# A change to a kernel

A Trainium2 kernel in raw Bass. Each change is traced through the code before it is run; then its result is given, and at the end why.

## The inputs

The reference program's inputs, by name, type and shape:

~~~text
x: float32 [8, 112, 256]
ctx_1024: float32 [8, 375, 256]
mask_1xSxS2_ik0: int32 [1, 112, 375]
mask_BxSxS2_ik1: int32 [8, 112, 375]
g_xattn: float32 [4]
g_ffn: float32 [4]
L0_xattn_qkv_w: float32 [768, 256]
L0_xattn_qkv_b: float32 [768]
L0_xattn_sa_out_w: float32 [256, 256]
L0_xattn_sa_out_b: float32 [256]
L0_xattn_in_proj_w: float32 [768, 256]
L0_xattn_in_proj_b: float32 [768]
L0_xattn_mha_out_w: float32 [256, 256]
L0_xattn_mha_out_b: float32 [256]
L0_xattn_lin1_w: float32 [1024, 256]
L0_xattn_lin1_b: float32 [1024]
L0_xattn_lin2_w: float32 [256, 1024]
L0_xattn_lin2_b: float32 [256]
L0_xattn_ln1_g: float32 [256]
L0_xattn_ln1_b: float32 [256]
L0_xattn_ln2_g: float32 [256]
L0_xattn_ln2_b: float32 [256]
L0_xattn_ln3_g: float32 [256]
L0_xattn_ln3_b: float32 [256]
L0_ffn_W_r: float32 [256, 256]
L0_ffn_W_k: float32 [256, 256]
L0_ffn_W_v: float32 [256, 256]
L0_ffn_mu_r: float32 [256]
L0_ffn_mu_k: float32 [256]
L1_xattn_Wq: float32 [256, 128]
L1_xattn_bq: float32 [128]
L1_xattn_Wk: float32 [256, 128]
L1_xattn_bk: float32 [128]
L1_xattn_Wv: float32 [256, 128]
L1_xattn_bv: float32 [128]
L1_xattn_Wo: float32 [128, 256]
L1_xattn_bo: float32 [256]
L1_ffn_gate_w: float32 [16, 256]
L1_ffn_Wg: float32 [16, 512, 256]
L1_ffn_Wu: float32 [16, 512, 256]
L1_ffn_Wd: float32 [16, 256, 512]
L1_ffn_Ws_g: float32 [512, 256]
L1_ffn_Ws_u: float32 [512, 256]
L1_ffn_Ws_d: float32 [256, 512]
L2_xattn_Wq: float32 [256, 256]
L2_xattn_bq: float32 [256]
L2_xattn_Wk: float32 [256, 256]
L2_xattn_bk: float32 [256]
L2_xattn_Wv: float32 [256, 256]
L2_xattn_bv: float32 [256]
L2_xattn_Wo: float32 [256, 256]
L2_xattn_bo: float32 [256]
L2_ffn_ln1_w: float32 [2, 256]
L2_ffn_ln1_b: float32 [2, 256]
L2_ffn_ln2_w: float32 [2, 256]
L2_ffn_ln2_b: float32 [2, 256]
L2_ffn_wq: float32 [2, 256, 256]
L2_ffn_wk: float32 [2, 256, 256]
L2_ffn_wv: float32 [2, 256, 256]
L2_ffn_wo: float32 [2, 256, 256]
L2_ffn_bq: float32 [2, 256]
L2_ffn_bk: float32 [2, 256]
L2_ffn_bv: float32 [2, 256]
L2_ffn_bo: float32 [2, 256]
L2_ffn_gate_w: float32 [2, 256, 8]
L2_ffn_gate_b: float32 [2, 8]
L2_ffn_e_w1: float32 [2, 8, 256, 1024]
L2_ffn_e_b1: float32 [2, 8, 1024]
L2_ffn_e_w2: float32 [2, 8, 1024, 256]
L2_ffn_e_b2: float32 [2, 8, 256]
L3_xattn_w_q: float32 [256, 1024]
L3_xattn_w_k: float32 [256, 1024]
L3_xattn_w_v: float32 [256, 1024]
L3_xattn_w_o: float32 [1024, 256]
L3_ffn_w_gate: float32 [1024, 256]
L3_ffn_w_up: float32 [1024, 256]
L3_ffn_w_down: float32 [256, 1024]
~~~

## The kernel

This version passes the check below. Parts that the changes do not touch are left out, as marked.

~~~python
from contextlib import ExitStack
import numpy as np
import concourse.bass as bass
from concourse import mybir
F32 = mybir.dt.float32
BF16 = mybir.dt.bfloat16
I32 = mybir.dt.int32
U32 = mybir.dt.uint32
ALU = mybir.AluOpType
ACT = mybir.ActivationFunctionType
AX_X = mybir.AxisListType.X
B, T, C = 8, 112, 256
S2 = 375
P = 128
KC = C // P
LANES = 4
ITERS = B // LANES
# ... lines 18 to 21 left out
KEY_TILES, KEY_W = 3, S2 // 3
# ... lines 23 to 26 left out
E2, FF = 8, 1024
# ... lines 28 to 43 left out
        self.sem, self.base, self.times, self.lanes = sem, base, times, lanes
    def at(self, it, r=0, j=0):
        return self.sem, it * (self.times * self.lanes) + (self.base + r * self.lanes + j + 1)
# ... lines 47 to 56 left out
        sem, base = known[name]
# ... lines 58 to 61 left out
    def __init__(self, tiles, heads, d, keys, key_tiles, wq, wk, wv, bq=None, bk=None, bv=None,
                 mask=None, guard=False, masked=None, by_parity=None, q_rows=None, turned=None):
        self.tiles, self.heads, self.d, self.keys, self.key_tiles = tiles, heads, d, keys, key_tiles
# ... lines 65 to 69 left out
        self.group = 2 if self.whole_pairs else 1
# ... lines 71 to 85 left out
def flamingo(nc, A, out):
    ctx = ExitStack()
    with ctx:
# ... lines 89 to 95 left out
        psum = ctx.enter_context(nc.psum_tensor("psum", [P, 8, 512], F32))
        bank = [psum[:, i, :] for i in range(8)]
        bank_s, bank_t = bank[0:4], bank[4:8]
        bank_bf = [b.bitcast(BF16) for b in bank]
# ... lines 100 to 104 left out
        gates = sb("tanh_gates", [P, 8])
# ... lines 106 to 112 left out
        x_sums = sb("x_bn_sums", [T, LANES, 6])
# ... lines 114 to 144 left out
        stream = sb("stream", [P, 8192])
        LB = 4864
        arena = sb("arena", [P, LANES * LB])
        at = {"n": 0}
# ... lines 149 to 153 left out
        def three(ap, k):
            return ap.rearrange("p (k n) -> p k n", k=k)
# ... lines 156 to 164 left out
        w_o3 = three(cut(region0, 2048), 8)
# ... lines 166 to 181 left out
        xn, xa, y, xT, cT, qT, kT, V, E, PT, spread, wide, ga, accs, split, E_odd = ([] for _ in range(16))
# ... lines 183 to 212 left out
        OT = [three(w[:, 0:8 * T], 8) for w in wide]
        lanes = arena[:, :].rearrange("p (j w) -> p j w", j=LANES)
        PT_all = lanes[:, :, off["p"]:off["p"] + 4 * T]
        PT_odd = [lanes[:, :, off["w"] + 2 * T:off["w"] + 5 * T],
                  stream[:, 24 * P:24 * P + LANES * 3 * T].rearrange("p (j w) -> p j w", j=LANES)]
        inv_all, OT_all = lanes[:, :, off["n"]:off["n"] + T], lanes[:, :, off["w"]:off["w"] + 8 * T]
        V_keys = [three(stream[:, j * 6 * P:(j + 1) * 6 * P], 2) for j in range(LANES)]
        V_rows = [three(w[:, 768:1024], 2) for w in wide]
        sig_rows = [k[0:T, 0:C] for k in kT]
        first_rows = [stream[0:T, j * C:(j + 1) * C] for j in range(LANES)]
        sv_T = three(stream[:, 7168:7680], 4)
        made = three(stream[0:T, 6144:6912], 3)
        def pair_of(h, start, n):
            return lanes[:, 2 * h:2 * h + 2, start:start + n]
        qx = [a[:, 0:128].bitcast(BF16) for a in xa]
        xqT = [three(a[:, 0, :].bitcast(BF16), 2) for a in xT]
# ... lines 229 to 242 stand in the diff
        acc_pairs = [[lanes[0:T, 2 * h:2 * h + 2, off["w"] + 256 + it * C:off["w"] + 256 + (it + 1) * C]
                      for h in range(2)] for it in range(ITERS)]
        h2w = [three(arena[:, j * LB + off["c"]:j * LB + off["c"] + 2 * KC * T], 2) for j in range(LANES)]
        n = off["c"] + 72
# ... lines 247 to 250 left out
        before = arena[0:T, LB + n:LB + n + T]
# ... lines 252 to 312 left out
        a3 = Attention(8, 2, 64, S2, KEY_TILES, w_q3, w_k3, w_v3, mask=no_mask, masked=twice, turned=turned_stream)
        one = ("rstd_ready", "veps_ready")
        use = {k: n * ITERS for n, k in enumerate(("l0x", "l0f", "l1x", "rt", "l2x", "f0", "l3x", "l3f"))}
        s_xst, s_xvar, s_xveps, s_xrstd = (make(n) for n in ("x_summed", "x_var_ready", "x_veps_ready", "x_rstd_ready"))
# ... lines 317 to 333 left out
        for l in range(2):
            p_f.append(phase(ITERS, one + gate_steps + ("ids_ready", "cw_turned", "cwT_ready", "g_step", "hmean_sum", "hmean_ready"), **norm_counts(3 - l, 2 - 2 * l), turned=2, xT_ready=2,
                             proj_out=1, acc_kept=1, hmean_sum=l, hmean_ready=l, ids_ready=l, g_out=1, g_val=1,
                             g_maxed=1, g_step=5 + l, cw_turned=1, cwT_ready=1, cw_spread=1, b2_out=1, acc_ready=1,
                             **{n: 1 for n in gate_steps}, **attn_counts(af[l])))
        p_m.append(phase(MAX_TURNS, lanes=1, tok_turned=TOK_SLOTS, tok_xT=TOK_SLOTS, tok_h_out=2 * TOK_SLOTS,
                         tok_gelu=2 * TOK_SLOTS, tok_y_out=TOK_SLOTS, tok_y_kept=TOK_SLOTS))
        p_m.append(phase(ITERS, lanes=1, gu_out=2 * SEQ_ITEMS, e_gelu=2 * SEQ_ITEMS,
                         e_out=SEQ_ITEMS, added=SEQ_ITEMS))
# ... lines 343 to 349 stand in the diff
        (s_const, s_wl0, s_wl1, s_wl3, s_rows2, s_wf1, s_raw3, s_x, s_set, s_half,
         s_rpe, s_ract, s_topstep, s_sel, s_selTk,
         s_fold, s_folded, s_stored, s_rows_in, s_abs, s_wsum, s_wmean, s_tern, s_gadd, s_out) = (make(n) for n in (
# ... lines 353 to 371 left out
        def wait_first(eng, sem, value):
            eng.wait_ge(sem, value)
            eng.nop(nofuse=True)
        def x_stats(v, u, group, ready=None):
# ... lines 376 to 382 stand in the diff
            turn_of = bass.ds(group * LANES, LANES)
            wait_first(v, s_xvar, u * LANES + LANES)
            v.tensor_copy(x_mean[:, turn_of], x_mv[:, :, 0])
            v.tensor_scalar(x_veps[:, turn_of], x_mv[:, :, 1], EPS, None, ALU.add).then_inc(s_xveps, 1)
        def x_rstds(g, u, group):
            turn_of = bass.ds(group * LANES, LANES)
            wait_first(g, s_xveps, u + 1)
            g.tensor_tensor(x_rstd[:, turn_of], x_veps[:, turn_of], minus_half[0:T, :], ALU.pow).then_inc(s_xrstd, 1)
        def x_norm(v, k, p, it, dst):
            wait_first(v, s_xrstd, it + (use[k] + 1))
            for j in range(LANES):
                b = it * LANES + j
                v.tensor_scalar(dst(j), x_at(it, j), x_mean[:, bass.ds(b, 1)], x_rstd[:, bass.ds(b, 1)],
# ... lines 396 to 398 left out
        def norm_stats(v, p, it, r, src, ready=None):
            for h in range(2):
                for j in range(2 * h, 2 * h + 2):
                    if ready is not None:
                        wait_first(v, *ready(j))
                    v.bn_stats(stats[:, j, :], src(j)).then_inc(p["stats_done"].sem, 1)
# ... lines 405 to 407 left out
        def norm_rstd(g, p, it, r):
            for h in range(2):
                wait_first(g, *p["var_ready"].at(it, r, 2 * h + 1))
                of = slice(2 * h, 2 * h + 2)
                g.tensor_scalar(veps[:, of], mv[:, of, 1], EPS, None, ALU.add).then_inc(p["veps_ready"].sem, 1)
# ... lines 413 to 420 left out
        def keep_busy(pe, to, n):
            for _ in range(n):
                pe.matmul(to[:, 0:P], ident[:, :], ident[:, :], start=True, stop=True)
        def turn(pe, p, it, r, rn, src, idle=0, free=None):
            keep_busy(pe, bank_t[3], idle)
            for j in range(LANES):
                if free is not None and free(j) is not None:
                    pe.wait_ge(*free(j))
# ... lines 429 to 464 left out
        def keys_ahead(pe, a, p, it, js, keys_ready, keys_out):
            for j in js:
                pe.wait_ge(*keys_ready(it, j))
                if j >= 2:
                    pe.wait_ge(*p["k_ready"].at(it, 0, j - 2))
                matmuls(pe, keys_bank(j)[:, 0:a.keys], [(a.wk[:, c, 0:P], cT[j][:, c, :]) for c in range(KC)])\
                    .then_inc(keys_out.sem, 1)
        def keep_keys_ahead(act, a, p, it, js, keys_out):
            for j in js:
                act.wait_ge(*keys_out.at(0, j))
                if a.bk is None:
                    last = act.copy(kT[j][:, 0:a.keys], keys_bank(j)[:, 0:a.keys])
                else:
# ... lines 478 to 484 stand in the diff
                    if free is not None:
                        pe.wait_ge(*free(j))
                    pe.wait_ge(*p["xT_ready"].at(it, rx, j))
                    if keys_ready is not None:
                        pe.wait_ge(*keys_ready(it, j))
                else:
                    pe.wait_ge(*p["rowmin_ready"].at(it, m * a.steps - 1, j))
                k = keys_of(j)
                if m or j >= ahead:
                    matmuls(pe, bank_s[j][:, 0:a.keys], [(a.wk[:, c, f], k[:, c, :]) for c in range(KC)])
                matmuls(pe, bank_s[j][:, Q_AT:Q_AT + T], [(a.wq[:, c, f], xT[j][:, c, :]) for c in range(KC)])\
# ... lines 496 to 506 left out
            def scores_of(r):
                m, s = r // a.steps, r % a.steps
                for j in range(LANES):
# ... lines 510 to 514 left out
                    else:
                        pe.wait_ge(*p["rowmin_ready"].at(it, r - 1, j))
# ... lines 517 to 523 left out
            def turn_probs(r):
# ... lines 525 to 528 left out
                else:
                    pe.wait_ge(*p["v_ready"].at(it, m, LANES - 1))
                    if m:
                        pe.wait_ge(*p["rinv_T"].at(it, m - 1))
# ... lines 533 to 539 left out
            def outputs_of(r):
                m, s = r // a.steps, r % a.steps
                if s == 0:
                    if m:
                        pe.wait_ge(*p["o_T"].at(it, m - 1))
# ... lines 545 to 572 left out
            for m in range(a.tiles):
                for s in range(a.steps):
# ... lines 575 to 583 left out
                    more = m + 1 < a.tiles
                    if more:
# ... lines 586 to 590 left out
                    if more:
                        keys_queries(m + 1, 2)
                        keys_queries(m + 1, 3)
                    if not more and onto is not None:
# ... lines 595 to 600 stand in the diff
                        scores_of(r + 1)
                        values_of(m + 1, 1)
                    turn_sums(m)
                    if not more and onto is not None:
                        for j in range(2, LANES):
                            pe.wait_ge(*p["rowmin_ready"].at(it, r, j))
                            onto(j)
# ... lines 608 to 614 stand in the diff
                    v.wait_ge(*p["kq_out"].at(it, m, j))
                    for e in range(2):
                        v.tensor_scalar(split[j][:, e, :], bank_s[j][:, 0:T], col(a.bk, m), parity[:, e:e + 1],
                                        ALU.add, ALU.mult)
                elif m == 0 and j < ahead:
# ... lines 620 to 622 left out
                if b is None:
                    last = v.tensor_scalar(qT[j][:, 0, :], ps, -a.scale, None, ALU.mult)
                elif a.paired and not a.whole_pairs:
                    for e in range(2):
                        last = v.tensor_scalar(split[j][:, e, :], ps, b, a.q_rows[:, e:e + 1], ALU.add, ALU.mult)
# ... lines 628 to 640 left out
            def mask_and_min(r):
                if r >= 2:
                    wait_first(v, *p["probs_turned"].at(it, r - 2))
                for j in range(LANES):
# ... lines 645 to 650 left out
                    last.then_inc(p["rowmin_ready"].sem, 1)
# ... lines 652 to 669 left out
            def scale_heads(m):
                v.wait_ge(*p["probs_used"].at(it, (m + 1) * a.steps - 1))
                v.wait_ge(*p["rinv_T"].at(it, m))
                v.tensor_tensor(OT_all[:, :, m * T:(m + 1) * T], three(outs[:, 0:LANES * T], LANES), inv_all,
                                ALU.mult).then_inc(p["o_T"].sem, 1)
# ... lines 675 to 680 left out
            for m in range(a.tiles):
                for s in range(a.steps):
# ... lines 683 to 685 left out
                    if s + 1 < a.steps:
                        mask_and_min(r + 1)
                        if between is not None and r in between:
                            between[r]()
                        continue
                    more = m + 1 < a.tiles
                    if more:
# ... lines 693 to 695 left out
                    keep_rest(r)
                    if more:
                        keep_q(m + 1, 2)
                        keep_q(m + 1, 3)
# ... lines 700 to 705 stand in the diff
                        keep_v(m + 1, 3)
        def attend_scalar(act, a, p, it, ahead=0):
            def keep_k(m, j):
                if a.whole_pairs:
                    return
                act.wait_ge(*p["kq_out"].at(it, m, j))
                if a.bk is None:
                    last = act.copy(kT[j][:, 0:a.keys], bank_s[j][:, 0:a.keys])
                else:
                    last = act.activation(kT[j][:, 0:a.keys], bank_s[j][:, 0:a.keys], ACT.Identity,
                                          bias=col(a.bk, m))
                last.then_inc(p["k_ready"].sem, 1)
            def exps(r, j):
                act.wait_ge(*p["rowmin_ready"].at(it, r, j))
# ... lines 720 to 736 left out
            def keep_sums(m):
                act.wait_ge(*p["rinv_out"].at(it, m))
                act.copy(inv_all, three(turned_inv[:, 0:LANES * T], LANES)).then_inc(p["rinv_T"].sem, 1)
            for j in range(ahead, LANES):
                keep_k(0, j)
            for m in range(a.tiles):
# ... lines 743 to 752 left out
                more = m + 1 < a.tiles
# ... lines 754 to 761 left out
        def attend_gpsimd(g, a, p, it, between=None):
            for m in range(a.tiles):
# ... lines 764 to 771 left out
                if between is not None and m in between:
                    between[m]()
# ... lines 774 to 778 left out
        def add_on(pe, j, row_of, residual=False, more=None):
            pe.matmul(bank_s[j][0:T, 0:C], ident[0:T, 0:T], row_of, start=True, stop=False)
            if residual:
                for c in range(KC):
# ... lines 783 to 794 stand in the diff
            return X[:, it * LANES + j, :]
        def add_gated(v, p, it, src, gate, ready):
            for j in range(LANES):
                v.wait_ge(*ready(j))
                v.scalar_tensor_tensor(x_at(it, j), src(j), gates[0:T, gate:gate + 1], x_at(it, j), ALU.mult,
                                       ALU.add).then_inc(p["x_added"].sem, 1)
# ... lines 801 to 833 left out
        def ctx_ready(which):
            return lambda it, j: (s_ctx[j], it * 16 + (ctx_turn[which] * ITERS * 16 + 16))
# ... lines 836 to 842 left out
        def _(sp):
# ... lines 844 to 916 left out
            for it in range(ITERS):
                for j in range(LANES):
                    context("l2", it, j, p_l2x["v_out"].at(0, a2.tiles - 1, j) if it else None)
                    if it:
                        sp.wait_ge(*p_l2x["rowmin_ready"].at(0, a2.tiles * a2.steps - 1, j))
# ... lines 922 to 972 left out
                context("l3", 1, j, p_l3x["v_out"].at(0, a3.tiles - 1, j))
            for it in range(ITERS):
                for j in range(LANES):
                    sp.wait_ge(*p_l3f["x_added"].at(it, 0, j))
# ... lines 977 to 980 left out
        def _(g):
# ... lines 982 to 996 left out
            for it in range(ITERS):
# ... lines 998 to 1001 left out
                for n, name in enumerate(("ln3_g", "ln3_b")):
                    g.tensor_scalar(made[:, n, :], row(name), gates[0:T, 0:1], None, ALU.mult)                        .then_inc(p["rows_made"].sem, 1)
                g.tensor_tensor(made[:, 2, :], row("ln2_b"), row("lin2_b"), ALU.add).then_inc(p["rows_made"].sem, 1)
                g.wait_ge(*p["rows_made"].at(it, 2))
                for j in range(LANES):
                    g.tensor_tensor(x_at(it, j), x_at(it, j), made[:, 1, :], ALU.add).then_inc(p["x_shifted"].sem, 1)
# ... lines 1008 to 1012 left out
                for j in range(LANES):
                    g.wait_ge(*p["residual"].at(it, 0, j))
                    g.tensor_tensor(xa[j], xa[j], made[:, 2, :], ALU.add).then_inc(p["residual"].sem, 1)
# ... lines 1016 to 1021 left out
            def rstds_twice(group):
                of, n = slice(group * LANES, (group + 1) * LANES), 3 + 5 * group
                a, b = tiny[:, 15, :], tiny[:, 18, :]
                g.wait_ge(s_xrstd, use["f0"] + group + 1)
# ... lines 1026 to 1029 left out
                g.tensor_scalar(a, b, EPS, None, ALU.add).then_inc(s_half, 1)
# ... lines 1031 to 1275 left out
                act.activation(ga[u % 4], gate_bank[u % 3][0:T, :], ACT.Relu).then_inc(p["g_relu"].sem, 1)
# ... lines 1277 to 1288 left out
        def _(pe):
# ... lines 1290 to 1336 left out
                    last.then_inc(p["proj_out"].sem, 1)
# ... lines 1338 to 1349 left out
                project_out(pe, p, it, 1, w_o0, lambda j: p["o_T"].at(it, a0.tiles - 1), onto=True)
# ... lines 1351 to 1390 left out
                project_out(pe, p, it, 0, w_o1, lambda j: p["o_T"].at(it, a1.tiles - 1), onto=True)
            pe.wait_ge(s_wl1, 16 * 13)
            p = p_rt
            for it in range(ITERS):
# ... lines 1395 to 1400 left out
                for j in range(LANES):
                    if it == 0:
                        pe.wait_ge(*p_l1x["x_added"].at(ITERS - 1, 0, j))
# ... lines 1404 to 1482 left out
                project_out(pe, p, it, 0, w_o2, lambda j: p["o_T"].at(it, a2.tiles - 1), onto=True)
# ... lines 1484 to 1536 left out
            for l in range(2):
                p, first, at_norm = p_f[l], (xn, y), f_norms(l)
# ... lines 1539 to 1547 left out
                    project_out(pe, p, it, 0, w_f[l][3], lambda j: p["o_T"].at(it, af[l].tiles - 1), onto=True)
# ... lines 1549 to 1636 left out
                pe.wait_ge(s_half, 3)
                pe.matmul(bank[5][:, 0:3], one_col[:, 0:1].broadcast_to([P, P]), wabs[:, 0, :], start=True,
                          stop=True).then_inc(s_wsum, 1)
                pe.wait_ge(s_wmean, 1)
# ... lines 1641 to 1651 stand in the diff
            for it in range(ITERS):
                p = p_l3x
                if it:
                    keys_ahead(pe, a3, p, it, range(2), ctx_ready("l3"), keys_l3[0])
# ... lines 1656 to 1665 stand in the diff
                if h == 0:
# ... lines 1667 to 1674 stand in the diff
                last.then_inc(p["g_u_out"].sem, 1)
# ... lines 1676 to 1715 stand in the diff
                turn_hidden(1, j)
                if j:
                    down_of(1, j - 1)
            down_of(1, LANES - 1)
        @block.vector
        def _(v):
            v.wait_ge(s_x, 16 * 4)
            x_stats(v, use["l0x"], 0)
            v.tensor_reduce(parity[:, :], col("head_rows", 0, 8).rearrange("p (n k) -> p k n", k=2), AX_X, ALU.add)\
                .then_inc(s_set, 1)
            x_norm(v, "l0x", p_l0x, 0, lambda j: xn[j])
            v.tensor_copy(ident_bf[:, :], ident[:, :]).then_inc(p_x["x_added"].sem, LANES)
            v.tensor_scalar(omu[:, :], col("mu_r", 0, 4), -1.0, 1.0, ALU.mult, ALU.add).then_inc(s_set, 1)
# ... lines 1729 to 1743 left out
            for it in range(ITERS):
# ... lines 1745 to 1764 left out
                def sums_of(h):
                    for j in range(2 * h, 2 * h + 2):
                        v.wait_ge(*p["proj_out"].at(it, 2, j))
                        v.wait_ge(*p["residual"].at(it, 1, j))
                        v.tensor_tensor(y[j], bank_s[j][0:T, 0:C], xa[j], ALU.add).then_inc(p["summed"].sem, 1)
                        wait_first(v, *p["summed"].at(it, 0, j))
                        v.bn_stats(stats[:, j, :], y[j]).then_inc(p["stats_done"].sem, 1)
# ... lines 1772 to 1779 left out
                def added_of(h):
                    v.wait_ge(*p["rstd_ready"].at(it, 4 + h))
                    for j in range(2 * h, 2 * h + 2):
                        v.wait_ge(*p["normed"].at(it, 4 if it == ITERS - 1 else 3, j))
                        v.wait_ge(*p["x_shifted"].at(it, 0, j))
                        v.scalar_tensor_tensor(x_at(it, j), y[j], rstd[:, j:j + 1], x_at(it, j), ALU.mult,
                                               ALU.add).then_inc(p["x_added"].sem, 1)
# ... lines 1787 to 1801 left out
            def gate_values(it):
                for j in range(LANES):
                    v.wait_ge(*p_l0f["proj_out"].at(it, 0, j))
                    v.wait_ge(*p_l0f["sig"].at(it, 0, j))
                    v.tensor_tensor(xa[j], sig_rows[j], bank_s[j][0:T, 0:C], ALU.mult).then_inc(p_l0f["gated"].sem, 1)
# ... lines 1807 to 1822 left out
            for it in range(ITERS):
# ... lines 1824 to 1828 left out
                if it == ITERS - 1:
                    v.wait_ge(*p["o_T"].at(it, a1.tiles - 1))
# ... lines 1831 to 1876 left out
            for i in range(B // 2):
# ... lines 1878 to 1880 left out
                for s in range(2):
                    b = 2 * i + s
                    v.wait_ge(*p_sh["e_out"].at(i, 0, s))
                    v.scalar_tensor_tensor(X[:, b, :], bank[3 * s + 2][0:T, 0:C], gates[0:T, 5:6], X[:, b, :],
                                           ALU.mult, ALU.add).then_inc(p_sh["added"].sem, 1)
# ... lines 1886 to 1896 left out
            for it in range(ITERS):
# ... lines 1898 to 1907 left out
                if it == ITERS - 1:
                    v.wait_ge(*p["o_T"].at(it, a2.tiles - 1))
# ... lines 1910 to 1934 left out
            def gates_second(p, l, it):
# ... lines 1936 to 1946 left out
                v.tensor_scalar(tiny[:, 2, :], tiny[:, 1, :], 1.0, None, ALU.add).then_inc(p["g_step"].sem, 1)
# ... lines 1948 to 1963 left out
            def add_tokens(it, j):
                v.wait_ge(s_yg[j], TOP2 * (it + 1) * 16)
                for k in range(TOP2):
                    if k:
                        v.wait_ge(s_tokadd, it * SEQ_ITEMS + TOP2 * j + 1)
                    v.scalar_tensor_tensor(accs[j][:, it, :], tok_got[:, it, j, k, :], cw[:, it * LANES + j, k:k + 1],
                                           accs[j][:, it, :], ALU.mult, ALU.add).then_inc(s_tokadd, 1)
            def acc(it):
                return lambda j: accs[j][:, it, :]
            def norm_of_tokens(p, it, add=False):
                for h in range(2):
                    for j in range(2 * h, 2 * h + 2):
# ... lines 1976 to 1978 left out
                        v.bn_stats(stats[:, j, :], accs[j][:, it, :]).then_inc(p["stats_done"].sem, 1)
# ... lines 1980 to 2001 left out
            def add_pair(n):
# ... lines 2003 to 2008 left out
                v.scalar_tensor_tensor(dst, bank[4 + n % 2][0:T, 0:C], cw[:, it * LANES + j, k:k + 1], dst,
                                       ALU.mult, ALU.add).then_inc(p_m[1]["added"].sem, 1)
            def add_l2_ffn(it):
                for j in range(LANES):
                    b = it * LANES + j
                    v.wait_ge(*p_m[1]["added"].at(0, TOP2 * b + 1))
                    v.scalar_tensor_tensor(X[:, b, :], accs[j][:, it, :], gates[0:T, 6:7], X[:, b, :], ALU.mult,
                                           ALU.add).then_inc(s_gadd, 1)
            v.wait_ge(*end["l2x"])
            for l in range(2):
                p = p_f[l]
                v.wait_ge(s_rows2, 16 if l == 0 else 32)
                lanes_of = range(LANES)
# ... lines 2022 to 2055 left out
                v.tensor_reduce(used, fill, AX_X, ALU.add).then_inc(s_route, 1)
# ... lines 2057 to 2066 left out
                v.tensor_reduce(idf[:, n:n + 1], held[:, n, 0:MAX_TURNS], AX_X, ALU.add).then_inc(s_tid, 1)
                v.wait_ge(s_route, 6)
                v.tensor_reduce(placef, place, AX_X, ALU.add).then_inc(s_route, 1)
# ... lines 2070 to 2099 left out
                v.tensor_scalar(wabs[:, 1, :], bank[5][:, 0:3], 1.0 / (C * FF), EPS, ALU.mult, ALU.max).then_inc(s_wmean, 1)
                v.wait_ge(s_wmean, 1)
                v.reciprocal(wabs[:, 2, :], wabs[:, 1, :]).then_inc(s_wmean, 1)
                v.tensor_tensor(ffn_out_scale[:, :], wabs[:, 1, 2:3], gates[:, 7:8], ALU.mult).then_inc(s_wmean, 1)
# ... lines 2104 to 2108 left out
            def normalize_x(it):
                x_norm(v, "l3f", p_l3f, it, lambda j: x_rows[it][j])
            def largest_x(it):
                for j in range(LANES):
                    v.wait_ge(*p_l3f["normed"].at(it, 0, j))
# ... lines 2114 to 2120 stand in the diff
                v.reciprocal(t[:, 2, :], t[:, 1, :]).then_inc(done.sem, 1)
                v.tensor_tensor(t[:, 6, :], t[:, 1, :], t[:, 1, :], ALU.mult).then_inc(done.sem, 1)
                v.wait_ge(*done.at(0, first + 1))
                v.tensor_scalar(t[:, 3, :], t[:, 2, :], 127.0, None, ALU.mult).then_inc(done.sem, 1)
                v.wait_ge(*done.at(0, first + 2))
# ... lines 2126 to 2132 stand in the diff
            def quantize_x(it):
                for j in range(LANES):
                    v.wait_ge(*p_l3f["rows_step"].at(0, 0, X_ROUND_AT[it] + j))
                    if it:
                        v.wait_ge(*p_l3f["turned"].at(0, 0, j))
                    v.tensor_scalar(qx[j], x_steps[it][j], ROUND, 127.0, ALU.subtract, ALU.min)\
                        .then_inc(p_l3f["quantized"].sem, 1)
# ... lines 2140 to 2146 stand in the diff
                v.wait_ge(*p_l3f["g_sq"].at(0, 0, u))
                v.tensor_tensor(h_rows[it][j][:, h * 512:(h + 1) * 512], ga[u % 4], up_bank[u % 3][0:T, :], ALU.mult)\
                    .then_inc(p_l3f["h_part"].sem, 1)
            def largest_hidden(it, j):
                v.wait_ge(*p_l3f["h_part"].at(0, 0, it * UNITS + 2 * j + 1))
# ... lines 2152 to 2159 stand in the diff
                v.tensor_scalar(t[:, 10, :], t[:, 9, :], EPS, None, ALU.max).then_inc(done.sem, 1)
                v.wait_ge(*done.at(0, first + 1))
                v.reciprocal(t[:, 11, :], t[:, 10, :]).then_inc(done.sem, 1)
                v.tensor_scalar(t[:, 13, :], t[:, 10, :], 1.0 / 127.0, ffn_out_scale[0:T, 0:1], ALU.mult, ALU.mult)\
                    .then_inc(done.sem, 1)
                v.wait_ge(*done.at(0, first + 2))
                v.scalar_tensor_tensor(t[:, 12, :], t[:, 11, :], 127.0, t[:, 7, :], ALU.mult, ALU.mult)\
# ... lines 2167 to 2173 stand in the diff
                v.wait_ge(*p_l3f["rounded"].at(0, it, j))
                if it:
                    v.wait_ge(*p_l3f["q2_turned"].at(0, 0, j))
                v.tensor_scalar(hq[j], h_rows[it][j], ROUND, 127.0, ALU.subtract, ALU.min)\
                    .then_inc(p_l3f["quantized"].sem, 1)
            def keep_hidden(it, j):
                v.wait_ge(*p_l3f["q2_turned"].at(it, 0, j))
                if it:
                    v.wait_ge(*p_l3f["proj_out"].at(0, 0, j))
                v.tensor_scalar(hqT[j], three(turn_bank[:, 0:8 * T], 8), -128.0, None, ALU.max)\
                    .then_inc(p_l3f["q2T_ready"].sem, 1)
            def add_ffn(it, j):
                v.wait_ge(*p_l3f["proj_out"].at(it, 0, j))
                v.scalar_tensor_tensor(x_at(it, j), down_bank[0:T, 0:C], tinies[it][:, 13, j:j + 1], x_at(it, j), ALU.mult,
                                       ALU.add).then_inc(p_l3f["x_added"].sem, 1)
            v.wait_ge(s_gadd, B)
            for it in range(ITERS):
                p = p_l3x
                if it:
                    x_norm(v, "l3x", p, it, lambda j: xn[j])
# ... lines 2194 to 2247 stand in the diff
            quantize_hidden(1, LANES - 1)
            for j in lanes_of:
                keep_hidden(1, j)
                if j:
                    add_ffn(1, j - 1)
            add_ffn(1, LANES - 1)
def _lay_out(i):
# ... lines 2255 to 2266 left out
    group, expert, e8 = np.arange(P) // E2, np.arange(P) % E2, np.arange(E2)
# ... lines 2268 to 2331 left out
~~~

## The check

Each version is built for the chip and then run in the instruction-level simulator with its race detector on. The run must end, and the outputs must be finite and agree with the reference within bounds. A version can fail by a data race, a semaphore race, a deadlock, NaN or inf, wrong values, a read of memory that it has not written, or a refusal by the build. The simulator fills memory that was never written with NaN and refuses most reads of bytes that still belong to an earlier tile. The race detector takes semaphore waits and drains, with what follows from them, as order. Queue order serves between TensorE's matmuls and transposes, except in the row-tile case below; on another engine it does not order a compute instruction's write after an earlier compute instruction's read, whatever the distance. It also counts as data races, when nothing orders them, two engines on one PSUM bank and 32-partition quadrant, reads included; two matmuls from different row tiles of one tiling mode into one bank and quadrant; and two Pool instructions in which different Q7 cores both read or both write the same 16 partitions, the cores being counted from each operand's start partition. A wait on an engine's compute instruction covers its earlier compute instructions. Most reads of SBUF or PSUM bytes last written under another tensor's name are refused, padding included.

## Change 1, to the kernel above

~~~diff
--- before.py
+++ after.py
@@ -229,14 +229,16 @@
         hq = [a[0:T, :, :].rearrange("p k s -> p (k s)")[:, 0:512].bitcast(BF16) for a in cT]
         hqT = [three(stream[:, j * 4 * T:(j + 1) * 4 * T].bitcast(BF16), 8) for j in range(LANES)]
         n = 16 * T
-        h_rows = [[w[0:T, :] for w in wide], [stream[0:T, n + j * FF:n + (j + 1) * FF] for j in range(LANES)]]
+        h_rows = [[stream[0:T, n + j * FF:n + (j + 1) * FF] for j in range(LANES)], [w[0:T, :] for w in wide]]
         n += LANES * FF
         x_rows = [[stream[0:T, n + j * 2 * C:n + j * 2 * C + C] for j in range(LANES)], xn]
         x_steps = [[stream[0:T, n + j * 2 * C + C:n + (j + 1) * 2 * C] for j in range(LANES)], y]
         assert n + LANES * 2 * C <= 8192
         assert off["w"] + 1024 + 20 * LANES <= LB
         tinies = [tiny, three(arena[0:T, off["w"] + 1024:off["w"] + 1024 + 20 * LANES], 20)]
-        gate_bank, up_bank, turn_bank, down_bank = [bank[5], bank[0], bank[2]], [bank[6], bank[1], bank[3]], bank_bf[4], bank[7]
+        gate_bank, up_bank = [bank[0], bank[5], bank[2]], [bank[1], bank[6], bank[3]]
+        x_turn_bank, turn_bank, down_bank = [bank_bf[3], bank_bf[4]], bank_bf[4], bank[7]
+        proj3_bank = [bank[7], bank[0], bank[2], bank[3]]
         gate_rows = [[arena[0:E2, j * LB + at_:j * LB + at_ + T] for j in range(LANES)]
                      for at_ in (off["s"], off["c"] + 520)]
         gate_rows_all = [lanes[0:E2, :, at_:at_ + T] for at_ in (off["s"], off["c"] + 520)]
@@ -343,7 +345,8 @@
         p_l3x = phase(ITERS, one, **norm_counts(1), turned=1, xT_ready=1, proj_out=1, x_added=1,
                       **attn_counts(a3))
         UNITS = 2 * LANES
-        X_MAX_AT, X_ROUND_AT, H_MAX_AT = (0, 10), (4, 15), ((8, 9, 14, 19), (20, 21, 22, 23))
+        X_MAX_AT, X_ROUND_AT, H_MAX_AT = (0, 12), (4, 16), ((8, 9, 10, 11), (20, 21, 22, 23))
+        X_TINY_AT, H_TINY_AT, X_QUANT_AT, H_QUANT_AT = (0, 10), (5, 15), (0, 2), (1, 3)
         p_l3f = phase(ITERS, one + ("tiny_done",), normed=1, rows_step=3, tiny_done=10, rounded=1,
                       quantized=2, turned=1, xq_ready=1, g_u_out=2, g_relu=2, g_sq=2, h_part=2,
                       q2_turned=1, q2T_ready=1, proj_out=1, x_added=1)
@@ -376,7 +379,11 @@
             for j in range(LANES):
                 if ready is not None:
                     wait_first(v, *ready(j))
-                v.bn_stats(x_sums[:, j, :], x_at(group, j)).then_inc(s_xst, 1)
+                x_sums_of(v, group, j)
+            x_means(v, u, group)
+        def x_sums_of(v, group, j):
+            v.bn_stats(x_sums[:, j, :], x_at(group, j)).then_inc(s_xst, 1)
+        def x_means(v, u, group):
             for j in range(LANES):
                 wait_first(v, s_xst, u * LANES + (j + 1))
                 v.bn_aggr(x_mv[:, j, :], x_sums[:, j, :]).then_inc(s_xvar, 1)
@@ -478,7 +485,7 @@
                     last = act.activation(kT[j][:, 0:a.keys], keys_bank(j)[:, 0:a.keys], ACT.Identity,
                                           bias=col(a.bk, 0))
                 last.then_inc(p["k_ready"].sem, 1)
-        def attend_tensor(pe, a, p, it, rx, keys_of, keys_ready, onto=None, free=None, ahead=0):
+        def attend_tensor(pe, a, p, it, rx, keys_of, keys_ready, onto=None, free=None, ahead=0, last_step=None):
             def keys_queries(m, j):
                 f = slice(m * P, (m + 1) * P)
                 if m == 0:
@@ -595,6 +602,9 @@
                         for j in range(2):
                             pe.wait_ge(*p["rowmin_ready"].at(it, r, j))
                             onto(j)
+                    if not more and last_step is not None:
+                        pe.wait_ge(*p["rowmin_ready"].at(it, r, LANES - 1))
+                        last_step()
                     outputs_of(r)
                     if more:
                         values_of(m + 1, 0)
@@ -608,7 +618,7 @@
                     if more:
                         values_of(m + 1, 2)
                         values_of(m + 1, 3)
-        def attend_vector(v, a, p, it, between=None, ahead=0):
+        def attend_vector(v, a, p, it, between=None, ahead=0, last_step=None):
             def keep_q(m, j):
                 ps, b = bank_s[j][:, Q_AT:Q_AT + T], None if a.bq is None else col(a.bq, m)
                 if a.whole_pairs:
@@ -700,6 +710,8 @@
                         keep_v(m + 1, 0)
                         mask_and_min(r + 1)
                         keep_v(m + 1, 1)
+                    if not more and last_step is not None:
+                        last_step()
                     scale_heads(m)
                     if more:
                         keep_v(m + 1, 2)
@@ -783,12 +795,12 @@
                     pe.matmul(bank_s[j][0:T, c * P:(c + 1) * P], xT[j][:, c, :], ident[:, :], start=False, stop=False)
             if more is not None:
                 pe.matmul(bank_s[j][0:T, 0:C], ident[0:T, 0:T], more, start=False, stop=False)
-        def project_out(pe, p, it, r, w, ready, onto=False, stop=True):
-            for j in range(LANES):
+        def project_out(pe, p, it, r, w, ready, onto=False, stop=True, lanes_of=range(LANES), to=bank_s):
+            for j in lanes_of:
                 pe.wait_ge(*ready(j))
                 n = w.shape[1]
                 for c in range(n):
-                    last = pe.matmul(bank_s[j][0:T, 0:C], OT[j][:, c, :], w[:, c, :], start=(c == 0 and not onto),
+                    last = pe.matmul(to[j][0:T, 0:C], OT[j][:, c, :], w[:, c, :], start=(c == 0 and not onto),
                                      stop=(stop and c == n - 1))
                 last.then_inc(p["proj_out"].sem, 1)
         def x_at(it, j):
@@ -1641,11 +1653,11 @@
             def turn_quantized(it):
                 p = p_l3f
                 if it:
-                    pe.wait_ge(*p["xq_ready"].at(0, 0, LANES - 1))
-                for j in range(LANES):
-                    pe.wait_ge(*p["quantized"].at(0, it, j))
+                    pe.wait_ge(*p["q2T_ready"].at(0, 0, LANES - 1))
+                for j in range(LANES):
+                    pe.wait_ge(*p["quantized"].at(0, X_QUANT_AT[it], j))
                     for c in range(KC):
-                        last = pe.transpose(turn_bank[:, (j * KC + c) * T:(j * KC + c + 1) * T],
+                        last = pe.transpose(x_turn_bank[it][:, (j * KC + c) * T:(j * KC + c + 1) * T],
                                             qx[j][:, c * P:(c + 1) * P], ident_bf[0:T, 0:T])
                     last.then_inc(p["turned"].sem, 1)
             pe.wait_ge(s_wl3, 112)
@@ -1656,10 +1668,10 @@
                 turn(pe, p, it, 0, 0, xn if it else [a[:, 0, :] for a in accs], 0,
                      (lambda j: p["k_ready"].at(it, 0, 1) if j == 2 else None) if it
                      else lambda j: p_m[1]["added"].at(0, ITERS * SEQ_ITEMS - 2 + min(j, 1)))
-                attend_tensor(pe, a3, p, it, 0, lambda j: cT[j], ctx_ready("l3"), ahead=2 if it else 0)
-                if it:
-                    turn_quantized(0)
-                project_out(pe, p, it, 0, w_o3, lambda j: p["o_T"].at(it, a3.tiles - 1))
+                attend_tensor(pe, a3, p, it, 0, lambda j: cT[j], ctx_ready("l3"), ahead=2 if it else 0,
+                              last_step=(lambda: turn_quantized(0)) if it else None)
+                if it == 0:
+                    project_out(pe, p, it, 0, w_o3, lambda j: p["o_T"].at(it, a3.tiles - 1))
             p = p_l3f
             def gate_up_of(u):
                 it, j, h = u // UNITS, u % UNITS // 2, u % 2
@@ -1667,8 +1679,10 @@
                     pe.wait_ge(*p["xq_ready"].at(it, 0, j))
                 if u >= 3:
                     pe.wait_ge(*p["h_part"].at(0, 0, u - 3))
-                elif u:
-                    pe.wait_ge(*p_l3x["x_added"].at(ITERS - 1, 0, 2 * u - 1))
+                elif u == 2:
+                    pe.wait_ge(*p["xq_ready"].at(0, 0, LANES - 1))
+                elif u == 1:
+                    pe.wait_ge(*p_l3x["rinv_T"].at(ITERS - 1, a3.tiles - 1))
                 for dst, w in ((gate_bank[u % 3], w_tg), (up_bank[u % 3], w_tu)):
                     last = matmuls(pe, dst[0:T, :], [(xqT[j][:, c, :], w[:, c, h * 512:(h + 1) * 512])
                                                      for c in range(KC)])
@@ -1676,40 +1690,43 @@
             def turn_hidden(it, j):
                 if j:
                     pe.wait_ge(*p["q2T_ready"].at(it, 0, j - 1))
-                else:
-                    pe.wait_ge(*(p["q2T_ready"].at(0, 0, LANES - 1) if it else p["xq_ready"].at(1, 0, LANES - 1)))
-                pe.wait_ge(*p["quantized"].at(0, 2 + it, j))
+                elif it:
+                    pe.wait_ge(*p["xq_ready"].at(1, 0, LANES - 1))
+                pe.wait_ge(*p["quantized"].at(0, H_QUANT_AT[it], j))
                 for c in range(8):
                     last = pe.transpose(turn_bank[:, c * T:(c + 1) * T], hq[j][:, c * P:(c + 1) * P],
                                         ident_bf[0:T, 0:T])
                 last.then_inc(p["q2_turned"].sem, 1)
             def down_of(it, j):
-                if it or j:
-                    pe.wait_ge(*p["x_added"].at(it, 0, j - 1))
+                pe.wait_ge(*p["x_added"].at(it, 0, j - 1))
                 pe.wait_ge(*p["q2T_ready"].at(it, 0, j))
                 matmuls(pe, down_bank[0:T, 0:C], [(hqT[j][:, c, :], w_td[:, c, :]) for c in range(8)])\
                     .then_inc(p["proj_out"].sem, 1)
+            def projection(j):
+                if j:
+                    pe.wait_ge(*p["h_part"].at(0, 0, UNITS - 2 if j == 1 else UNITS - 3))
+                project_out(pe, p_l3x, ITERS - 1, 0, w_o3, lambda n: p_l3x["o_T"].at(ITERS - 1, a3.tiles - 1),
+                            lanes_of=(j,), to=proj3_bank)
             pe.wait_ge(s_tern, 9)
             for u in range(UNITS):
                 gate_up_of(u)
-            pe.wait_ge(*p["xq_ready"].at(0, 0, LANES - 1))
-            keep_busy(pe, bank[4], 20)
+            projection(0)
+            projection(1)
+            turn_hidden(0, 0)
+            projection(2)
+            turn_hidden(0, 1)
+            projection(3)
+            down_of(0, 0)
+            turn_hidden(0, 2)
+            down_of(0, 1)
+            turn_hidden(0, 3)
+            down_of(0, 2)
+            down_of(0, 3)
+            pe.wait_ge(*p["h_part"].at(0, 0, UNITS - 1))
+            keep_busy(pe, bank[5], 10)
             turn_quantized(1)
-            for u in range(UNITS, UNITS + 3):
+            for u in range(UNITS, 2 * UNITS):
                 gate_up_of(u)
-            turn_hidden(0, 0)
-            gate_up_of(UNITS + 3)
-            gate_up_of(UNITS + 4)
-            down_of(0, 0)
-            turn_hidden(0, 1)
-            gate_up_of(UNITS + 5)
-            gate_up_of(UNITS + 6)
-            down_of(0, 1)
-            turn_hidden(0, 2)
-            gate_up_of(UNITS + 7)
-            down_of(0, 2)
-            turn_hidden(0, 3)
-            down_of(0, 3)
             pe.wait_ge(*p["h_part"].at(0, 0, UNITS + 5))
             keep_busy(pe, bank[0], 20)
             for j in range(LANES):
@@ -2114,7 +2131,7 @@
                     v.tensor_reduce(tinies[it][:, 0, j:j + 1], x_rows[it][j], AX_X, ALU.max, apply_absolute_value=True)\
                         .then_inc(p_l3f["rows_step"].sem, 1)
             def scale_x(it):
-                t, done, first = tinies[it], p_l3f["tiny_done"], 5 * it
+                t, done, first = tinies[it], p_l3f["tiny_done"], X_TINY_AT[it]
                 v.wait_ge(*p_l3f["rows_step"].at(0, 0, X_MAX_AT[it] + LANES - 1))
                 v.tensor_scalar(t[:, 1, :], t[:, 0, :], EPS, None, ALU.max).then_inc(done.sem, 1)
                 v.wait_ge(*done.at(0, first))
@@ -2126,7 +2143,7 @@
                 v.scalar_tensor_tensor(t[:, 7, :], t[:, 6, :], cube_scale[0:T, 1:2], t[:, 1, :], ALU.mult, ALU.mult)\
                     .then_inc(done.sem, 1)
             def round_x(it):
-                v.wait_ge(*p_l3f["tiny_done"].at(0, 5 * it + 3))
+                v.wait_ge(*p_l3f["tiny_done"].at(0, X_TINY_AT[it] + 3))
                 for j in range(LANES):
                     v.tensor_scalar(x_steps[it][j], x_rows[it][j], tinies[it][:, 3, j:j + 1], ROUND, ALU.mult, ALU.add)\
                         .then_inc(p_l3f["rows_step"].sem, 1)
@@ -2140,7 +2157,7 @@
             def keep_quantized(it):
                 for j in range(LANES):
                     v.wait_ge(*p_l3f["turned"].at(it, 0, LANES - 1))
-                    v.tensor_scalar(xqT[j], three(turn_bank[:, j * 2 * T:(j + 1) * 2 * T], 2), -128.0, None, ALU.max)\
+                    v.tensor_scalar(xqT[j], three(x_turn_bank[it][:, j * 2 * T:(j + 1) * 2 * T], 2), -128.0, None, ALU.max)\
                         .then_inc(p_l3f["xq_ready"].sem, 1)
             def multiply(u):
                 it, j, h = u // UNITS, u % UNITS // 2, u % 2
@@ -2152,8 +2169,8 @@
                 v.tensor_reduce(tinies[it][:, 8, j:j + 1], h_rows[it][j], AX_X, ALU.max, apply_absolute_value=True)\
                     .then_inc(p_l3f["rows_step"].sem, 1)
             def scale_hidden(it):
-                t, done, first = tinies[it], p_l3f["tiny_done"], 10 + 5 * it
-                v.wait_ge(*done.at(0, 5 * it + 4))
+                t, done, first = tinies[it], p_l3f["tiny_done"], H_TINY_AT[it]
+                v.wait_ge(*done.at(0, X_TINY_AT[it] + 4))
                 v.wait_ge(*p_l3f["rows_step"].at(0, 0, H_MAX_AT[it][LANES - 1]))
                 v.tensor_tensor(t[:, 9, :], t[:, 8, :], t[:, 7, :], ALU.mult).then_inc(done.sem, 1)
                 v.wait_ge(*done.at(0, first))
@@ -2167,7 +2184,7 @@
                     .then_inc(done.sem, 1)
             def round_hidden(it, j):
                 if j == 0:
-                    v.wait_ge(*p_l3f["tiny_done"].at(0, 10 + 5 * it + 4))
+                    v.wait_ge(*p_l3f["tiny_done"].at(0, H_TINY_AT[it] + 4))
                 v.tensor_scalar(h_rows[it][j], h_rows[it][j], tinies[it][:, 12, j:j + 1], ROUND, ALU.mult, ALU.add)\
                     .then_inc(p_l3f["rounded"].sem, 1)
             def quantize_hidden(it, j):
@@ -2194,54 +2211,57 @@
                 x_stats_ahead(v, "l3x", p, it)
                 if it:
                     attend_vector(v, a3, p, it, {4: lambda: normalize_x(0), 6: lambda: largest_x(0), 8: lambda: scale_x(0),
-                                                 10: lambda: round_x(0), 12: lambda: quantize_x(0)}, ahead=2)
-                    keep_quantized(0)
+                                                 10: lambda: round_x(0), 12: lambda: quantize_x(0)}, ahead=2,
+                                  last_step=lambda: keep_quantized(0))
                 else:
                     attend_vector(v, a3, p, it)
-                add_gated(v, p, it, lambda j: bank_s[j][0:T, 0:C], 3, lambda j: p["proj_out"].at(it, 0, j))
+                    add_gated(v, p, it, lambda j: bank_s[j][0:T, 0:C], 3, lambda j: p["proj_out"].at(it, 0, j))
             p = p_l3f
-            x_stats(v, use["l3f"] + 1, 1, lambda j: p_l3x["x_added"].at(ITERS - 1, 0, j))
             lanes_of = range(LANES)
+            def add_attended(j):
+                v.wait_ge(*p_l3x["proj_out"].at(ITERS - 1, 0, j))
+                v.scalar_tensor_tensor(x_at(1, j), proj3_bank[j][0:T, 0:C], gates[0:T, 3:4], x_at(1, j), ALU.mult,
+                                       ALU.add).then_inc(p_l3x["x_added"].sem, 1)
+                wait_first(v, *p_l3x["x_added"].at(ITERS - 1, 0, j))
+                x_sums_of(v, 1, j)
+            def quantize_rows(it, j):
+                round_hidden(it, j)
+                quantize_hidden(it, j)
             def hidden_pair(it, j):
                 multiply(it * UNITS + 2 * j)
                 multiply(it * UNITS + 2 * j + 1)
-            hidden_pair(0, 0)
-            largest_hidden(0, 0)
-            hidden_pair(0, 1)
+            for j in lanes_of:
+                hidden_pair(0, j)
+                largest_hidden(0, j)
+            scale_hidden(0)
+            quantize_rows(0, 0)
+            add_attended(0)
+            quantize_rows(0, 1)
+            add_attended(1)
+            quantize_rows(0, 2)
+            keep_hidden(0, 0)
+            quantize_rows(0, 3)
+            add_attended(2)
+            keep_hidden(0, 1)
+            add_attended(3)
+            x_means(v, use["l3f"] + 1, 1)
+            keep_hidden(0, 2)
+            add_ffn(0, 0)
             normalize_x(1)
-            largest_hidden(0, 1)
-            hidden_pair(0, 2)
+            add_ffn(0, 1)
             largest_x(1)
-            largest_hidden(0, 2)
             scale_x(1)
-            hidden_pair(0, 3)
+            keep_hidden(0, 3)
             round_x(1)
-            largest_hidden(0, 3)
+            add_ffn(0, 2)
             quantize_x(1)
-            scale_hidden(0)
+            add_ffn(0, 3)
             keep_quantized(1)
             for j in lanes_of:
-                round_hidden(0, j)
-            for j in lanes_of:
-                quantize_hidden(0, j)
-            hidden_pair(1, 0)
-            keep_hidden(0, 0)
-            largest_hidden(1, 0)
-            hidden_pair(1, 1)
-            keep_hidden(0, 1)
-            largest_hidden(1, 1)
-            add_ffn(0, 0)
-            hidden_pair(1, 2)
-            keep_hidden(0, 2)
-            largest_hidden(1, 2)
-            add_ffn(0, 1)
-            hidden_pair(1, 3)
-            keep_hidden(0, 3)
-            largest_hidden(1, 3)
-            add_ffn(0, 2)
+                hidden_pair(1, j)
+                largest_hidden(1, j)
             scale_hidden(1)
             round_hidden(1, 0)
-            add_ffn(0, 3)
             for j in range(1, LANES):
                 round_hidden(1, j)
                 quantize_hidden(1, j - 1)
~~~

### Trace

1. The diff, hunk by hunk.
- Line 229: `h_rows` swaps, so trip 0 lives in `stream` and trip 1 in `wide`. `gate_bank` becomes banks 0, 5, 2 and `up_bank` banks 1, 6, 3. New names: `x_turn_bank` = banks 3, 4 and `proj3_bank` = banks 7, 0, 2, 3.
- Line 343: new count tables for `rows_step`, `tiny_done` and `quantized`.
- Line 376: `x_stats` splits into `x_sums_of` and `x_means`.
- Lines 478 to 700: a `last_step` hook, placed before `outputs_of(r)` on TensorE and before `scale_heads(m)` on VectorE.
- Line 783: `project_out` takes `lanes_of` and `to`.
- Line 1641: `turn_quantized` waits on `q2T_ready` for trip 1 and writes `x_turn_bank[it]`.
- Line 1656: `turn_quantized(0)` moves into the last attention step; the trip-1 projection is deferred.
- Line 1667: new waits for u = 1 and u = 2 in `gate_up_of`.
- Line 1676: `turn_hidden(0, 0)` loses its first wait, `down_of` loses `if it or j:`, `projection` is new, and the TensorE order is rewritten.
- Lines 2114 to 2167: the tables are used; `keep_quantized` reads `x_turn_bank[it]`.
- Line 2194: the VectorE order is rewritten with `add_attended` and `quantize_rows`.

2. Count tables against the new VectorE order. `at(it, r, j)` gives `it*times*lanes + base + r*lanes + j + 1`.
- `rows_step`: `largest_x(0)` takes indices 0 to 3, `round_x(0)` 4 to 7, `largest_hidden(0, *)` 8 to 11, `largest_x(1)` 12 to 15, `round_x(1)` 16 to 19, `largest_hidden(1, *)` 20 to 23. This equals (0, 12), (4, 16), (8..11), (20..23).
- `tiny_done`, one lane, five increments per block: `scale_x(0)` 0 to 4, `scale_hidden(0)` 5 to 9, `scale_x(1)` 10 to 14, `scale_hidden(1)` 15 to 19. This equals (0, 10) and (5, 15).
- `quantized`: x(0) gives values 1 to 4, hidden(0) 5 to 8, x(1) 9 to 12, hidden(1) 13 to 16, so r = 0, 1, 2, 3 as `X_QUANT_AT` and `H_QUANT_AT` state. All three tables fit.

3. `down_of` without its guard. For (0, 0) the line `pe.wait_ge(*p["x_added"].at(it, 0, j - 1))` yields `base + 0`. Does that order anything? With `p = p_l3f`, the value is the count before any `add_ffn`, so it is already reached. For (0, 1) it is base+1, the increment of `add_ffn(0, 0)`; for (1, 0) it is base+4, `add_ffn(0, 3)`. Whether the semaphore is shared by name with `p_l3x`, so that base includes its increments, is decided in lines 47 to 61, which are left out; `sem, base = known[name]` shows a running base per name.

4. Bank 7. `projection(0)` writes it, `add_attended(0)` reads it, `down_of(0, 0)` writes it again. Is the overwrite ordered after the read? `down_of(0, 0)` waits `q2T_ready.at(0, 0, 0)`, incremented by `keep_hidden(0, 0)`, which VectorE issues after `add_attended(0)` and `add_attended(1)`. A wait on an engine's compute instruction covers its earlier compute instructions, so that line closes it. `projection(0)` itself follows `gate_up_of(7)`, whose `h_part` wait is later than every VectorE attention instruction, `scale_heads` included.

5. The other projection banks. Units u map to (gate, up): u%3 = 0 to (0, 1), 1 to (5, 6), 2 to (2, 3).
- `projection(1)` writes bank 0, last used by u = 6. It waits `h_part.at(0, 0, 6)`. `multiply(6)` waits `g_sq` of u = 6, which follows the Relu read of the gate bank.
- `projection(2)` and `projection(3)` write banks 2 and 3, last used by u = 5; they wait `UNITS - 3` = 5.
- Trip 1: `gate_up_of(8)` writes banks 2 and 3, `gate_up_of(9)` banks 0 and 1. u = 8 waits `xq_ready.at(1, 0, 0)` from `keep_quantized(1)`, issued after `add_attended(3)`. The projections have been read by then.

6. `turn_quantized(0)` into bank 3, which is `bank_s[3]`. TensorE first waits `rowmin_ready.at(it, r, LANES - 1)`, the VectorE step that consumes the last scores of lane 3. Whether ScalarE's `exps` reads PSUM or SBUF lies in lines 720 to 736, left out; elsewhere the printed code rewrites `bank_s[j]` on the same semaphore, as in `onto(j)`. `keep_quantized(0)` waits `turned.at(0, 0, 3)`, so it reads bank 3 only after all four lanes are written. The width is 4·2·112 = 896 bf16, inside the bank's 1024. `quantize_x(0)` runs at r = 12 of the between table, ahead of the last step, so `quantized` 1 to 4 can be met without a cycle.

7. First units. u = 0 writes banks 0 and 1 after `xq_ready.at(0, 0, 0)`, later on VectorE than the last `mask_and_min`. u = 1 writes banks 5 and 6 after `rinv_T` of tile 7, ScalarE's copy out of `turned_inv`. Does anything still read banks 5 or 6? `scale_heads(7)` reads `outs` after `keep_quantized(0)`, and u = 1 does not wait on `o_T`. The bank of `outs` is defined in left-out lines. The removed code wrote banks 5 and 6 at u = 0 after `project_out`, which had waited `o_T`; that wait is now absent, so this access is open only if `outs` sits in bank 5 or 6. u = 2 writes bank 3 after `xq_ready.at(0, 0, 3)`, the last read of `x_turn_bank[0]`.

8. Bank 4. `turn_hidden(0, 0)` has lost its wait. It follows `projection(1)`, which waited `o_T` of tile 7 and `h_part` 6, so attention readers are finished. `turn_hidden(0, j)` waits `q2T_ready` of j-1. `turn_quantized(1)` waits `q2T_ready.at(0, 0, 3)`, and `turn_hidden(1, 0)` waits `xq_ready.at(1, 0, 3)`. Each overwrite has its reader's semaphore. `keep_busy(pe, bank[5], 10)` follows `h_part` of u = 7, the last user of banks 5 and 6.

9. SBUF moves. `OT[j]` lies in `wide[j]` and is now read late by `projection(j)`. Does `multiply` overwrite it? Trip 0 writes `stream` instead, and trip 1 writes `wide` after `keep_quantized(1)`, long after `add_attended(3)` waited `proj_out`. `h_rows[0]` covers `stream` columns 1792 to 5887, overlapping `V_keys` (0 to 3071) and the `PT_odd` part from 3072. `multiply(0)` comes after `scale_heads(7)`, which waits `probs_used` of the last step. `hqT` is columns 0 to 1791 and `x_rows[0]` starts at 5888, so both are disjoint. `xqT[j]` aliases `xT[j]`, last read by the queries of tile 7, before `turned`. `normalize_x(1)` writes `xn` and `round_x(1)` writes `y`, both free after the last attention step. `hq[j]` aliases `cT[j]`, read last by tile 7, which precedes `g_u_out`.

10. Cycles. VectorE: `add_attended(1)` needs `projection(1)`, which needs `o_T` of tile 7 and `h_part` 6. `keep_hidden(0, 0)` needs `turn_hidden(0, 0)`, needing `quantized` 5. `turn_hidden(0, 1)` needs `keep_hidden(0, 0)`, issued before `add_attended(2)`. `add_ffn(0, 0)` needs `down_of(0, 0)`. `turn_hidden(0, 3)` needs `keep_hidden(0, 2)` and follows `down_of(0, 1)`, which needs `add_ffn(0, 0)`; `add_ffn(0, 1)` precedes `keep_hidden(0, 3)` in matching order. `turn_quantized(1)` needs `quantize_x(1)`, after `add_ffn(0, 2)`, whose `down_of(0, 2)` is earlier on TensorE. `s_xst` still receives four increments before `x_means`. No cycle appears.

11. Weighing. No printed line shows a certain fault. The possible ones are data races: u = 1 writing banks 5 and 6 against `outs`, and the bank 3 transposes against ScalarE, both resting on left-out definitions. The riskiest printed access is `down_of(0, 0)` over the projection in bank 7, closed by `pe.wait_ge(*p["q2T_ready"].at(it, 0, j))`. The version is expected to pass, with a data race as the likeliest alternative.

Verdict before the run: it passes the check (chance of passing: 62 in 100).

### Result

The version failed with a data race.

~~~text
PsumBankConflict: PSUM bank conflict (core 0): Activation READ(psum) and the earlier PE WRITE(psum) both use PSUM bank 0, partitions 0-31, and nothing orders them: the earlier instruction is PE instruction #6930 and engine Activation is only synchronized with PE instructions through #6921.
Prior Instruction I-12940 :  PE Matmult out=[dt.float32@psum_set:[[4096, 128], [1, 128]]] in=[dt.float32@identity_set:[[128, 128], [1, 128]], dt.float32@identity_set:[[128, 128], [1, 128]]] start_tensor_calc=True stop_tensor_calc=True tile_size=(128, 128) tile_position=(0, 0) 
Current Instruction I-4286 : ACT Activation wait:S[g_u_out]>=16 out=[dt.float32@arena_set+16567:[[19456, 112], [1, 512]]] in=[dt.float32@psum_set:[[4096, 112], [1, 512]], 0, 1, 0] func=ActivationFunctionType.Relu  update:S[g_relu]++1
~~~

## Trying a fix

The later access is ScalarE's Relu, 512 columns wide, waiting `S[g_u_out]>=16`: unit 15, the last. The earlier one is TensorE instruction #6930, an identity-by-identity matmul of 128 columns into bank 0, as `keep_busy` issues; ScalarE knows TensorE only through #6921. `pe.wait_ge(*p["h_part"].at(0, 0, UNITS + 5))` proves only unit 13 consumed. Before, 13 % 3 = 1 chose banks 0 and 1, so `keep_busy(pe, bank[0], 20)` was safe. The changed `gate_bank` puts unit 13 on banks 5 and 6 and unit 15 on 0 and 1, so the filler overwrites unit 15's gate output before its Relu. The filler needs a bank that unit 13 released: bank 5. Waiting for unit 15 instead would also order it, but would hold the filler back. The other late filler, into bank 5 after unit 7, already matches.

~~~diff
--- before.py
+++ after.py
@@ -1729,5 +1729,5 @@
                 gate_up_of(u)
             pe.wait_ge(*p["h_part"].at(0, 0, UNITS + 5))
-            keep_busy(pe, bank[0], 20)
+            keep_busy(pe, bank[5], 20)
             for j in range(LANES):
                 turn_hidden(1, j)
~~~

`h_part` of unit 13 follows `g_sq` and the Relu of that unit, so bank 5 has no reader left, and no later unit uses it: 14 takes banks 2 and 3, 15 takes 0 and 1. No count or space changes. What remains is the tail, where `turn_hidden(1, j)` and `down_of(1, j)` use banks 4 and 7 behind `xq_ready`, `q2T_ready` and `x_added`. A hidden race or wrong values there is possible but unlikely. Chance of passing: 90 in 100.

The patched version passed the check.

The patched version passed (it was not run on a chip), so bank 5 is free for the filler at that point and no second fault showed. The patch cures the fault: the filler's writes leave the bank that unit 15 still reads. It gives up nothing, neither an overlap nor a part of the change. The literal in `keep_busy(pe, bank[5], 10)` needs no mending. The pass does not test single hunks of the change alone.

## Why change 1 failed

Two engines must not meet on one PSUM bank and quadrant unordered. That is the check's rule, and the Trainium skill, "PSUM — Partial Sum Buffer", gives it as a collision error in which readers get wrong data. Before the change, the index-13 wait freed the very bank named. A chip could be harmed, depending on timing (not run): without a collision, filler landing before the Relu overwrites 128 gate columns with the identity.

The trace in hindsight. No step visited the context lines `pe.wait_ge(*p["h_part"].at(0, 0, UNITS + 5))` and `keep_busy(pe, bank[0], 20)`. Step 5 wrote the new map but ran trip 1 only for u = 8 and 9, never the last units. Step 8 checked the added `keep_busy(pe, bank[5], 10)` and passed over the unchanged filler, whose bank is a literal that did not move with `gate_bank`. Putting 13, 14 and 15 into step 5's map would have shown bank 0 live past the wait. Step 11's "No printed line shows a certain fault" is false, and so is its naming of `down_of(0, 0)` in bank 7 as the riskiest printed access. Step 3's "so it is already reached" does not follow. If the base of `x_added` counts the increments under `p_l3x`, as `sem, base = known[name]` suggests, the wait holds `down_of(0, 0)` until `add_attended(3)`; the left-out lines decide it, and the fault does not turn on it.

The two possible races of steps 6 and 7, bank 3 against ScalarE and u = 1 against `outs`, stand unchanged in the patched version, and the check reported neither. The counts of steps 2 and 9 recount correctly.

To carry over. When a change reorders a list of PSUM banks indexed by `u % 3`, recompute every unchanged line that names a bank by literal number, filler matmuls included, and confirm that the wait before it frees that bank.
